# Graph-attention kernel: first adjacency strip started before the weight and layernorm setup, setup scratch moved to other arena regions, last products interleaved with the tail projections

A Trainium2 kernel in raw Bass, reviewed for correctness before it was run.

## The reference

~~~python
import numpy as np
import jax
import jax.numpy as jnp
def _softmax(x, axis=-1):
    return jax.nn.softmax(x, axis=axis)
def _gelu(x):
    return jax.nn.gelu(x, approximate=True)
def _silu(x):
    return jax.nn.silu(x)
def _sigmoid(x):
    return jax.nn.sigmoid(x)
def _layernorm(x, axis=-1, eps=1e-5):
    m = jnp.mean(x, axis=axis, keepdims=True)
    v = jnp.var(x, axis=axis, keepdims=True)
    return (x - m) / jnp.sqrt(v + eps)
def _scatter_add(tgt, idx, src, axis=0):
    return tgt.at[idx].add(src)
def _segment_sum(src, seg, n):
    return jax.ops.segment_sum(src, seg, n)
kernel_name = 'mk_adj_preln_d1_adj_128_a03a24'
def setup_inputs(seed: int = 0):
    np.random.seed(seed)
    _w = jnp.asarray
    def _rec_inputs():
        import jax
        import jax.numpy as jnp
        _gk = jax.random.key(seed)
        x = -0.000929 + 1 * jax.random.normal(jax.random.fold_in(_gk, 1), (8192, 128), jnp.float32)
        _a = jax.random.bernoulli(jax.random.fold_in(_gk, 2), 0.000976562, (8192, 8192))
        _a = jnp.logical_or(_a, jnp.eye(8192, dtype=bool))
        _af = _a.astype(jnp.float32)
        _af = _af * jax.random.uniform(jax.random.fold_in(_gk, 3), (8192, 8192), jnp.float32, 0.05, 1e+09)
        adj = _af
        return x, adj
    x, adj = _rec_inputs()
    def _L0_gnn_setup():
        import jax, jax.numpy as jnp
        import numpy as np
        N, F_IN, F_OUT, H = (8192, 128, 128, 4)
        NEG = -1000000000.0
        key = jax.random.key(seed)
        k1, k2, k3, k4, k5 = jax.random.split(key, 5)
        x = jax.random.normal(k1, (N, F_IN), dtype=jnp.float32)
        edge = jax.random.uniform(k2, (N, N)) < 0.05
        mask = jnp.where(edge, 0.0, NEG).astype(jnp.float32)
        def xavier(k, shape, fan_in, fan_out):
            lim = float(np.sqrt(6.0 / (fan_in + fan_out)))
            return jax.random.uniform(k, shape, minval=-lim, maxval=lim, dtype=jnp.float32)
        W = xavier(k3, (H, F_IN, F_OUT), F_IN, F_OUT)
        a_src = xavier(k4, (H, F_OUT), F_OUT, 1)
        a_tgt = xavier(k5, (H, F_OUT), F_OUT, 1)
        return {'x': x, 'mask': mask, 'W': W, 'a_src': a_src, 'a_tgt': a_tgt}
    _L0_gnn_all = _L0_gnn_setup()
    _L0_gnn_in = {k: v for k, v in _L0_gnn_all.items() if k in ('W', 'a_src', 'a_tgt', )}
    del _L0_gnn_all
    return {
        "x": x,
        "adj": adj,
        "L0_gnn_W": _L0_gnn_in["W"],
        "L0_gnn_a_src": _L0_gnn_in["a_src"],
        "L0_gnn_a_tgt": _L0_gnn_in["a_tgt"],
    }
def reference(x, adj, L0_gnn_W, L0_gnn_a_src, L0_gnn_a_tgt):
    import jax
    import jax.numpy as jnp
    def _L0_gnn_ref(x, mask, W, a_src, a_tgt):
        import jax, jax.numpy as jnp
        import numpy as np
        N, F_IN, F_OUT, H = (8192, 128, 128, 4)
        NEG = -1000000000.0
        proj = jnp.einsum('nf,hfo->hno', x, W)
        s_src = jnp.einsum('hno,ho->hn', proj, a_src)
        s_tgt = jnp.einsum('hno,ho->hn', proj, a_tgt)
        scores = jax.nn.leaky_relu(s_src[:, :, None] + s_tgt[:, None, :], negative_slope=0.2)
        attn = jax.nn.softmax(mask[None, :, :] + scores, axis=1)
        vals = jnp.einsum('hij,hjo->hio', attn, proj)
        vals = vals + x[None, :, :]
        vals = jax.nn.elu(vals)
        return vals.mean(axis=0)
    h = jnp.maximum(_layernorm(x, axis=-1), 0.0)
    x = x + _L0_gnn_ref(h, adj, L0_gnn_W, L0_gnn_a_src, L0_gnn_a_tgt)
    return x
_drawn_inputs = setup_inputs
def setup_inputs(seed=0):
    import zlib
    import numpy as np
    out = dict(_drawn_inputs(seed))
    spreads = {}
    factors = {}
    for name, (base, spread) in spreads.items():
        noise = np.random.default_rng([zlib.crc32(name.encode()), seed]).standard_normal(out[name].shape)
        drawn = base * np.exp(spread * noise) if base else spread * noise
        out[name] = jnp.asarray(drawn.astype(out[name].dtype))
    for name, factor in factors.items():
        out[name] = (out[name] * factor).astype(out[name].dtype)
    return out
~~~

## The kernel before

This version passed the check below.

~~~python
from contextlib import ExitStack
import concourse.bass as bass
from concourse import mybir
P = 128
F32 = mybir.dt.float32
F16 = mybir.dt.float16
FP8 = mybir.dt.float8e5
I32 = mybir.dt.int32
ALU = mybir.AluOpType
ACT = mybir.ActivationFunctionType
AX = mybir.AxisListType
EPS = 1e-5
SLOPE = 0.2
KAPPA = 2.0 ** -5
GAP = 16.5 / KAPPA
UNDERFLOW = 105.0
ROUNDING = 2.0 ** -22
HSCALE = 2.0 ** 12
class Arena:
    def __init__(self, tensor, start=0):
        self.tensor, self.at = tensor, start
    def take(self, dims, dt=F32, size=4):
        count = 1
        for d in dims:
            count *= d
        words = count * size // 4
        assert self.at + words <= self.tensor.shape[1], (self.at, words)
        v = self.tensor[:, self.at:self.at + words]
        self.at += words
        if size != 4:
            v = v.bitcast(dt)
        names = "abcd"[:len(dims)]
        if len(dims) > 1:
            v = v.rearrange("p (" + " ".join(names) + ") -> p " + " ".join(names),
                            **{n: d for n, d in zip(names, dims)})
        return v
def gat_kernel(nc, x, adj, W, a_src, a_tgt, out):
    N, F = x.shape
    H, _, O = W.shape
    NT = N // P
    CH = 8
    NC = NT // CH
    assert F == P and O == P and H * O == 512 and NT % (2 * CH) == 0
    with ExitStack() as ctx:
        def sb(name, shape, dt=F32):
            return ctx.enter_context(nc.sbuf_tensor(name, shape, dt))
        c = dict(N=N, F=F, H=H, O=O, NT=NT, CH=CH, NC=NC)
        c["w_sb"] = sb("w_sb", [P, H, O])
        c["wst"] = sb("wst", [P, 2 * H])
        c["ident"] = sb("ident", [P, P])
        c["ones"] = sb("ones", [P, P])
        c["mean"] = sb("mean", [P, NT])
        c["rstd"] = sb("rstd", [P, NT])
        c["nmr"] = sb("nmr", [P, NT])
        c["flag"] = sb("flag", [1, 1], I32)
        c["arena"] = sb("arena", [P, 52150])
        c["x_t"] = x.rearrange("(t p) f -> p t f", p=P)
        c["out_t"] = out.rearrange("(t p) f -> p t f", p=P)
        c["adj_t"] = adj.rearrange("(t p) j -> p t j", p=P)
        c["psum"] = [ctx.enter_context(nc.psum_tensor(f"ps{b}", [P, 1024], F32)) for b in range(4)]
        peaked_path(nc, ctx, c, W, a_src, a_tgt)
        dense_path(nc, ctx, c)
def peaked_path(nc, ctx, c, W, a_src, a_tgt):
    F, H, O, NT = (c[k] for k in ("F", "H", "O", "NT"))
    w_sb, wst, ident, ones, mean, rstd, nmr, flag = (
        c[k] for k in ("w_sb", "wst", "ident", "ones", "mean", "rstd", "nmr", "flag"))
    x_t, out_t, adj_t = (c[k] for k in ("x_t", "out_t", "adj_t"))
    NP = 4
    PT = NT // NP
    G = 8
    NG = NT // G
    RT = NT // G
    RC = RT * P
    LAST_MAX = 5
    def sem(name):
        return ctx.enter_context(nc.semaphore(name))
    A = Arena(c["arena"])
    acc = A.take([NT, P])
    h4 = A.take([NT, F])
    units = A.take([G, G, RC], FP8, 1)
    U0 = A.at - G * G * RC // 4
    strips = A.take([2, NT, P])
    S0 = A.at - 2 * NT * P
    rowmax = A.take([2, P])
    parts = A.take([2, G, 2, F], F16, 2)
    cert = A.take([2, G + 1])
    hist = A.take([NT, G + 1])
    cmx = A.take([2])
    small = A.take([4])
    bad = A.take([4])
    tot = A.take([NT])
    wsq = A.take([2 * H])
    flag_f = A.take([1])
    B = Arena(c["arena"], U0)
    a_bc = B.take([2, H, O])
    a_w = B.take([2, H, O])
    stats = B.take([NT, 6])
    half = B.take([NT])
    var = B.take([NT])
    D = Arena(c["arena"], S0)
    BT = 4
    x_rows = D.take([2, RT, F])
    stage = D.take([2, RC])
    v = D.take([2, BT, H, O])
    e = D.take([2, H, O])
    s2 = D.take([BT, 2, O])
    s1 = D.take([BT, O])
    osb = D.take([2, RT, O])
    turned_ps = [c["psum"][b][:, :].rearrange("p (t i) -> p t i", i=P) for b in range(2)]
    prod_ps = [c["psum"][2 + b] for b in range(2)]
    proj_ps = [c["psum"][b // 2][:, (b % 2) * 512:(b % 2 + 1) * 512] for b in range(4)]
    s_w = sem("weights_landed")
    s_x = [sem(f"x{i}_landed") for i in range(NP)]
    s_ones = sem("ones_set")
    s_ident = sem("ident_set")
    s_set = sem("setup_vector")
    s_sqrt = sem("setup_sqrt")
    s_stat = sem("layernorm_statistics")
    s_pool = sem("layernorm_steps")
    s_acc0 = sem("acc_cleared")
    s_hi = sem("high_parts")
    s_parts = sem("parts_ready")
    f_kept = sem("cert_kept")
    f_in = [sem(f"strip_piece{i}_landed") for i in range(2 * NP)]
    f_turn = sem("range_turned")
    f_exp = sem("range_exped")
    f_max = sem("half_strip_max")
    f_mt = sem("maxima_turned")
    f_mx = sem("column_max")
    f_nb = sem("bias_ready")
    f_prod = sem("range_product")
    f_acc = sem("range_added")
    w_pe = sem("waited_tensor")
    w_act = sem("waited_scalar")
    w_pool = sem("waited_gpsimd")
    t_x = [sem(f"x_rows{b}_landed") for b in range(2)]
    t_p = sem("tail_projected")
    t_v = sem("tail_v")
    t_e = sem("tail_exp")
    t_u = sem("tail_exp_below_one")
    t_m = sem("tail_elu")
    t_s2 = sem("tail_two_heads")
    t_s1 = sem("tail_head_sum")
    t_o = sem("tail_rows")
    t_out = [sem(f"tail_stored{b}") for b in range(2)]
    g_d = sem("check_vector")
    g_n = sem("check_norms")
    g_b = sem("check_turned")
    def unit(parity, k, r):
        return units[:, k, r, :] if parity == 0 else units[:, r, k, :]
    def order(s, r):
        place = LAST_MAX + 1 if r == G else r + (r > LAST_MAX)
        return (1 + (G + 1) * s + place) % 2
    def strips_of(engine, body, before_products=None):
        def group(g, parity, product, strips_here):
            for k in strips_here:
                body(g, parity, k, k % 2, product, k == G - 1 and isinstance(g, int) and g == NG - 1)
        group(0, 0, False, range(G))
        if before_products:
            before_products()
        with engine.Fori(0, (NG - 2) // 2) as gg:
            group(gg * 2 + 1, 1, True, range(G))
            group(gg * 2 + 2, 0, True, range(G))
        group(NG - 1, 1, True, range(G))
    def tail_of(engine, body):
        with engine.Fori(0, G // 2 - 1) as kk:
            body(kk, True)
        body(G // 2 - 1, False)
    CHECKS = 18
    with nc.Block() as block:
        @block.sync
        def _(sp):
            sp.sem_inc(f_turn, 2 * G)
            sp.dma_start(w_sb[:, :, :], W.rearrange("h f o -> f h o")).then_inc(s_w, 16)
            sp.dma_start(a_bc[:, 0], a_src.partition_broadcast(P)).then_inc(s_w, 16)
            sp.dma_start(a_bc[:, 1], a_tgt.partition_broadcast(P)).then_inc(s_w, 16)
            for i in range(NP):
                sp.dma_start(h4[:, i * PT:(i + 1) * PT, :], x_t[:, i * PT:(i + 1) * PT, :]).then_inc(s_x[i], 16)
            with sp.Fori(0, NT // 2) as ss:
                for q in range(2):
                    for i in range(NP):
                        sp.wait_ge(f_turn, (ss * 2 + q) * G + (i + 1) * (G // NP))
                        sp.dma_start(strips[:, q, i * PT:(i + 1) * PT, :],
                                     adj_t[:, i * PT:(i + 1) * PT, bass.ds((ss * 2 + q) * P, P)]
                                     ).then_inc(f_in[q * NP + i], 16)
            sp.wait_ge(f_turn, (NT + 2) * G)
            for q in range(2):
                sp.dma_start(x_rows[:, q], x_t[:, q * RT:(q + 1) * RT, :]).then_inc(t_x[q], 16)
            def tail(kk, more):
                for q in range(2):
                    sp.wait_ge(t_o, (kk * 2 + q + 1) * (RT // BT))
                    if more:
                        sp.dma_start(x_rows[:, q], x_t[:, bass.ds((kk * 2 + q + 2) * RT, RT), :]).then_inc(t_x[q], 16)
                    sp.dma_start(out_t[:, bass.ds((kk * 2 + q) * RT, RT), :], osb[:, q]).then_inc(t_out[q], 16)
            tail_of(sp, tail)
            for q in range(2):
                sp.wait_ge(t_out[q], 16 * (G // 2 + 1))
        @block.gpsimd
        def _(pool):
            pool.sem_inc(t_out[0], 16)
            pool.sem_inc(t_out[1], 16)
            pool.memset(ones[:, :], 1.0).then_inc(s_ones, 1)
            pool.wait_ge(s_ones, 1)
            pool.affine_select(ident[:, :], ones[:, :], pattern=[[-1, P]], compare_op=ALU.is_equal,
                               fill=0.0, base=0, channel_multiplier=1).then_inc(s_ident, 1)
            pool.sem_inc(f_kept, 2)
            pool.memset(acc, 0.0).then_inc(s_acc0, 1)
            pool.wait_ge(s_stat, 4)
            halves = [slice(0, NT // 2), slice(NT // 2, NT)]
            def spread(a, half_):
                return a[:, half_].unsqueeze(2).to_broadcast([P, NT // 2, F])
            def layernorm_step(i):
                t = halves[i % 2]
                if i >= 2:
                    pool.wait_ge(s_pool, i - 1)
                if i < 2:
                    ins = pool.tensor_tensor(h4[:, t, :], h4[:, t, :], spread(rstd, t), ALU.mult)
                elif i < 4:
                    ins = pool.tensor_tensor(h4[:, t, :], h4[:, t, :], spread(nmr, t), ALU.add)
                else:
                    ins = pool.tensor_scalar(h4[:, t, :], h4[:, t, :], 0.0, HSCALE, ALU.max, ALU.mult)
                ins.then_inc(s_pool, 1)
            def split(g, parity):
                rows = h4[:, bass.ds(g * G, G), :]
                pool.tensor_copy(parts[:, parity, :, 0, :], rows).then_inc(s_hi, 1)
                pool.wait_ge(s_hi, g + 1)
                pool.sem_inc(w_pool, 1)
                pool.tensor_tensor(parts[:, parity, :, 1, :], rows, parts[:, parity, :, 0, :],
                                   ALU.subtract).then_inc(s_parts, 1)
            def strip(g, parity, k, q, product, is_last):
                pool.wait_ge(f_exp, (g * G + k + 1) * G + 2)
                pool.tensor_copy(hist[:, g * G + k, :], cert[:, q, :]).then_inc(f_kept, 1)
                if not product and k < 6:
                    layernorm_step(k)
                if k == 6:
                    if not product:
                        pool.wait_ge(s_pool, 6)
                    split(g, parity)
            strips_of(pool, strip)
            def tail(kk, more):
                for b in range(2 * RT // BT):
                    n = kk * (2 * RT // BT) + b
                    q, at = b * BT // RT, b * BT % RT
                    pool.wait_ge(t_m, (n + 1) * BT + 2)
                    pool.tensor_tensor(s2, v[:, b % 2, :, 0:2, :], v[:, b % 2, :, 2:4, :], ALU.add).then_inc(t_s2, 1)
                    pool.wait_ge(t_s2, n + 3)
                    pool.tensor_tensor(s1, s2[:, :, 0, :], s2[:, :, 1, :], ALU.add).then_inc(t_s1, 1)
                    pool.wait_ge(t_s1, 2 * n + 1)
                    pool.sem_inc(w_pool, 1)
                    pool.tensor_scalar(s1, s1, 1.0 / H, None, ALU.mult).then_inc(t_s1, 1)
                    if at == 0:
                        pool.wait_ge(t_x[q], (kk + 1) * 16)
                        pool.wait_ge(t_out[q], (kk + 1) * 16)
                    pool.wait_ge(t_s1, 2 * n + 2)
                    pool.tensor_tensor(osb[:, q, at:at + BT, :], s1, x_rows[:, q, at:at + BT, :],
                                       ALU.add).then_inc(t_o, 1)
            tail_of(pool, tail)
        @block.tensor
        def _(pe):
            def turn_maxima(s, b):
                pe.wait_ge(f_max, s * 2 + 2)
                for hf in range(2):
                    mm = pe.transpose(turned_ps[b][:, hf, :], rowmax[:, hf, :], ident[:, :])
                mm.then_inc(f_mt, 1)
            def product_part(block01, r, parity, out_ps):
                for part in range(2):
                    for n in range(RC // 512):
                        mm = pe.matmul(out_ps[:, n * 512:(n + 1) * 512], parts[:, parity, r, part, :],
                                       block01[:, n * 512:(n + 1) * 512],
                                       start=(r == 0 and part == 0), stop=(r == G - 1 and part == 1))
                return mm
            def strip(g, parity, k, q, product, is_last):
                s = g * G + k
                pe.wait_ge(f_exp, s * G + 1)
                if product and k == 0:
                    pe.wait_ge(s_parts, g)
                if product:
                    pe.wait_ge(f_acc, s - G + 1)
                    pe.sem_inc(w_pe, 1)
                done = 0
                for r in range(G):
                    while product and done < min(G, r + 2):
                        mm = product_part(unit(parity, k, done), done, 1 - parity, prod_ps[q])
                        done += 1
                        if done == G:
                            mm.then_inc(f_prod, 1)
                    if r == 1:
                        pe.wait_ge(f_mx, s + 1)
                        pe.wait_ge(f_exp, s * G + 2)
                    elif r == G - 1 and not is_last:
                        pe.wait_ge(f_mx, s + 2)
                    elif r > LAST_MAX:
                        pe.wait_ge(f_exp, s * G + r + 2 - (r == G - 1))
                    elif r > 1:
                        pe.wait_ge(f_exp, s * G + r + 1)
                    if r % (G // NP) == 0:
                        pe.wait_ge(f_in[q * NP + r // (G // NP)], (s - q) * 8 + 16)
                    for m in range(RT):
                        mm = pe.transpose(turned_ps[order(q, r)][:, m, :], strips[:, q, r * RT + m, :], ident[:, :])
                    mm.then_inc(f_turn, 1)
                    if r == LAST_MAX and not is_last:
                        pe.wait_ge(f_exp, s * G + LAST_MAX + 2)
                        turn_maxima(s + 1, order(q, G))
            def last_product(k, q):
                pe.wait_ge(f_acc, k + NT - G + 1)
                for r in range(G):
                    mm = product_part(unit(0, k, r), r, 1, prod_ps[q])
                mm.then_inc(f_prod, 1)
            def tail(k):
                pe.wait_ge(f_acc, k + NT - G + 3)
                for m in range(RT):
                    pe.wait_ge(t_v, k * RT + m + 1)
                    pe.matmul(proj_ps[m % 4], stage[:, k % 2, m * P:(m + 1) * P],
                              w_sb[:, :, :].rearrange("f h o -> f (h o)"), start=True, stop=True).then_inc(t_p, 1)
                if k + 2 < G:
                    last_product(k + 2, k % 2)
            pe.wait_ge(s_ident, 1)
            turn_maxima(0, 0)
            strips_of(pe, strip)
            pe.wait_ge(s_parts, NG)
            pe.wait_ge(f_exp, NT * G + 2)
            last_product(0, 0)
            pe.wait_ge(g_d, 1)
            pe.matmul(proj_ps[3][:, 0:2 * H], ones[:, :], wsq[:, :], start=True, stop=True).then_inc(g_n, 1)
            last_product(1, 1)
            pe.wait_ge(g_d, CHECKS - 2)
            pe.transpose(proj_ps[2][0:1, 0:P], bad[:, 0:1], ident[:, :]).then_inc(g_b, 1)
            pe.wait_ge(g_d, CHECKS)
            for k in range(G):
                tail(k)
        @block.scalar
        def _(act):
            def strip(g, parity, k, q, product, is_last):
                s = g * G + k
                act.wait_ge(f_nb, s + 1)
                act.wait_ge(f_kept, s + 1)
                for r in range(G):
                    act.wait_ge(f_turn, s * G + r + 1 + 2 * G)
                    act.sem_inc(w_act, 1)
                    act.activation(unit(parity, k, r), turned_ps[order(q, r)][:, :, :].rearrange("p t i -> p (t i)"),
                                   ACT.Exp, scale=KAPPA, bias=cert[:, q, G:G + 1],
                                   accum_out=cert[:, q, r:r + 1], saturate=False).then_inc(f_exp, 1)
            def tail(kk, more):
                for m in range(2 * RT):
                    n = kk * 2 * RT + m
                    act.wait_ge(t_v, n + 5)
                    act.wait_ge(t_m, n + 1)
                    act.activation(e[:, m % 2], v[:, m // BT % 2, m % BT], ACT.Exp).then_inc(t_e, 1)
                    act.wait_ge(t_e, n + 1)
                    act.activation(e[:, m % 2], e[:, m % 2], ACT.Relu, scale=-1.0, bias=1.0).then_inc(t_u, 1)
            act.sem_inc(f_exp, 2)
            act.wait_ge(s_set, 4)
            act.activation(half[:, :], var[:, :], ACT.Sqrt).then_inc(s_sqrt, 1)
            strips_of(act, strip)
            tail_of(act, tail)
        @block.vector
        def _(dve):
            def strip_max(s, q, landed):
                for hf in range(2):
                    for i in range(NP // 2):
                        dve.wait_ge(f_in[q * NP + hf * NP // 2 + i], landed)
                    dve.tensor_reduce(rowmax[:, hf, :],
                                      strips[:, q, hf * NT // 2:(hf + 1) * NT // 2, :].rearrange("p t c -> p c t"),
                                      AX.X, ALU.max).then_inc(f_max, 1)
            def column_max(s, b, q):
                dve.wait_ge(f_mt, s + 1)
                dve.tensor_reduce(cmx[:, 0:1], turned_ps[b][:, 0:2, :], AX.XY, ALU.max).then_inc(f_mx, 1)
                dve.wait_ge(f_mx, s + 1)
                dve.wait_ge(f_kept, s + 1)
                dve.tensor_scalar(cert[:, q, G:G + 1], cmx[:, 0:1], -KAPPA, None, ALU.mult).then_inc(f_nb, 1)
            def strip(g, parity, k, q, product, is_last):
                s = g * G + k
                if not is_last:
                    strip_max(s + 1, 1 - q, (s + q) * 8 + 16)
                    column_max(s + 1, order(q, G), 1 - q)
                if product:
                    dve.wait_ge(f_prod, s - G + 1)
                    rows = acc[:, k * RT:(k + 1) * RT, :].rearrange("p t i -> p (t i)")
                    dve.scalar_tensor_tensor(rows, prod_ps[q][:, :], 1.0 / HSCALE, rows,
                                             ALU.mult, ALU.add).then_inc(f_acc, 1)
            def last_add(k, q):
                dve.wait_ge(f_prod, k + NT - G + 1)
                dve.scalar_tensor_tensor(stage[:, q, :], prod_ps[q][:, :], 1.0 / HSCALE,
                                         acc[:, bass.ds(k * RT, RT), :].rearrange("p t i -> p (t i)"),
                                         ALU.mult, ALU.add).then_inc(f_acc, 1)
            def tail(kk, more):
                def elu(n, m):
                    dve.wait_ge(t_u, n + 1)
                    tile = v[:, m // BT % 2, m % BT]
                    dve.scalar_tensor_tensor(tile, e[:, m % 2], -1.0, tile, ALU.mult, ALU.max).then_inc(t_m, 1)
                for q in range(2):
                    for mq in range(RT):
                        m = q * RT + mq
                        n = kk * 2 * RT + m
                        dve.wait_ge(t_p, n + 1)
                        if m % BT == 0:
                            dve.wait_ge(t_s2, kk * (2 * RT // BT) + m // BT + 1)
                        dve.scalar_tensor_tensor(v[:, m // BT % 2, m % BT],
                                                 h4[:, n, :].unsqueeze(1).to_broadcast([P, H, O]), 1.0 / HSCALE,
                                                 proj_ps[m % 4].rearrange("p (h o) -> p h o", h=H),
                                                 ALU.mult, ALU.add).then_inc(t_v, 1)
                        if m > 1:
                            elu(n - 2, m - 2)
                    if more:
                        last_add(kk * 2 + q + 2, q)
                for m in range(2 * RT - 2, 2 * RT):
                    elu(kk * 2 * RT + m, m)
            dve.sem_inc(f_acc, 2)
            dve.sem_inc(t_v, 4)
            dve.sem_inc(t_m, 2)
            dve.sem_inc(t_s2, 2)
            dve.wait_ge(s_w, 48)
            for k in range(2):
                ins = dve.tensor_tensor(a_w[:, k], w_sb[:, :, :], a_bc[:, k], ALU.mult)
            ins.then_inc(s_set, 1)
            dve.wait_ge(s_set, 1)
            dve.tensor_reduce(wst[:, :].rearrange("p (k h) -> p k h", k=2), a_w, AX.X, ALU.add).then_inc(s_set, 1)
            dve.wait_ge(s_set, 2)
            dve.tensor_tensor(wsq, wst[:, :], wst[:, :], ALU.mult).then_inc(g_d, 1)
            for i in range(NP):
                dve.wait_ge(s_x[i], 16)
                for t in range(i * PT, (i + 1) * PT):
                    ins = dve.bn_stats(stats[:, t, :], h4[:, t, :])
            ins.then_inc(s_set, 1)
            dve.wait_ge(s_set, 3)
            me, qe, mo, qo = (stats[:, :, i] for i in (1, 2, 4, 5))
            dve.tensor_tensor(mean[:, :], me, mo, ALU.add)
            dve.tensor_tensor(half, me, mo, ALU.subtract)
            dve.tensor_tensor(var, qe, qo, ALU.add).then_inc(s_stat, 1)
            dve.wait_ge(s_stat, 1)
            dve.tensor_scalar(mean[:, :], mean[:, :], 0.5, None, ALU.mult)
            dve.tensor_scalar(var, var, 1.0 / F, EPS, ALU.mult, ALU.add)
            dve.scalar_tensor_tensor(half, half, 0.25, half, ALU.mult, ALU.mult).then_inc(s_stat, 1)
            dve.wait_ge(s_stat, 2)
            dve.tensor_tensor(var, var, half, ALU.add).then_inc(s_set, 1)
            dve.wait_ge(s_sqrt, 1)
            dve.reciprocal(rstd[:, :], half).then_inc(s_stat, 1)
            dve.wait_ge(s_stat, 3)
            dve.scalar_tensor_tensor(nmr[:, :], mean[:, :], -1.0, rstd[:, :], ALU.mult, ALU.mult).then_inc(s_stat, 1)
            strip_max(0, 0, 16)
            column_max(0, 0, 0)
            strips_of(dve, strip, lambda: dve.wait_ge(s_acc0, 1))
            last_add(0, 0)
            dve.wait_ge(f_kept, NT + 2)
            lim, neg, nrm = small[:, 0:1], small[:, 1:2], small[:, 2:3]
            count = [1]
            def done(ins):
                ins.then_inc(g_d, 1)
                count[0] += 1
                dve.wait_ge(g_d, count[0])
            done(dve.tensor_reduce(tot, hist[:, :, 0:G], AX.X, ALU.add))
            done(dve.tensor_scalar(tot, tot, 1.0, None, ALU.not_equal))
            done(dve.tensor_reduce(bad[:, 1:2], tot, AX.X, ALU.max))
            done(dve.tensor_reduce(lim, hist[:, :, G], AX.X, ALU.max))
            done(dve.tensor_reduce(neg, hist[:, :, G], AX.X, ALU.min))
            done(dve.tensor_scalar(neg, neg, -1.0, None, ALU.mult))
            done(dve.tensor_tensor(lim, lim, neg, ALU.max))
            done(dve.tensor_scalar(lim, lim, -ROUNDING / KAPPA, GAP - UNDERFLOW, ALU.mult, ALU.add))
            done(dve.tensor_scalar(lim, lim, 0.0, None, ALU.max))
            done(dve.tensor_tensor(lim, lim, lim, ALU.mult))
            dve.wait_ge(g_n, 1)
            done(dve.tensor_reduce(nrm, proj_ps[3][:, 0:2 * H], AX.X, ALU.max))
            done(dve.tensor_scalar(nrm, nrm, 4.0 * F * 1.02, None, ALU.mult))
            done(dve.tensor_tensor(nrm, nrm, lim, ALU.is_lt))
            done(dve.tensor_scalar(bad[:, 2:3], nrm, -1.0, 1.0, ALU.mult, ALU.add))
            done(dve.tensor_tensor(bad[:, 0:1], bad[:, 1:2], bad[:, 2:3], ALU.max))
            dve.wait_ge(g_b, 1)
            done(dve.tensor_reduce(flag_f[0:1, 0:1], proj_ps[2][0:1, 0:P], AX.X, ALU.max))
            done(dve.tensor_copy(flag[:, :], flag_f[0:1, 0:1]))
            assert count[0] == CHECKS
            last_add(1, 1)
            tail_of(dve, tail)
def dense_path(nc, ctx, c):
    N, H, O, NT, CH, NC = (c[k] for k in ("N", "H", "O", "NT", "CH", "NC"))
    w_sb, wst, ident, rstd, nmr, flag, x_t, out_t, adj_t = (
        c[k] for k in ("w_sb", "wst", "ident", "rstd", "nmr", "flag", "x_t", "out_t", "adj_t"))
    def sem(name):
        return ctx.enter_context(nc.semaphore(name))
    A = Arena(c["arena"])
    h = A.take([NT, P])
    big = A.take([H * NT * P])
    src_all = big.rearrange("p (h t i) -> p h t i", h=H, t=NT)
    proj = big.rearrange("p (t h o) -> p t h o", t=NT, h=H)
    nat = [A.take([CH * P]) for b in range(2)]
    z = A.take([H, CH, P])
    hc = A.take([P])
    hT = A.take([P])
    w_bc = A.take([H, P])
    src_row = A.take([H, P])
    st = A.take([NT, 2 * H])
    smax = A.take([H])
    nsmax = A.take([NC, H])
    csum = A.take([NC, H])
    nmax = A.take([NT, H])
    rsum = A.take([NT, H])
    xrow = A.take([O])
    fin = A.take([O])
    v = A.take([H, O])
    e = A.take([H, O])
    pT = [c["psum"][b][:, :].rearrange("p (c i) -> p c i", i=P) for b in range(2)]
    pW = c["psum"][2][:, 0:512].rearrange("p (h i) -> p h i", h=H)
    pH = c["psum"][2][:, 512:512 + P]
    pO = c["psum"][3][:, 0:512].rearrange("p (h i) -> p h i", h=H)
    d_h0 = sem("d_x_landed")
    d_h = sem("d_h_ready")
    d_wbc = sem("d_wbc")
    d_hc = sem("d_hc_copied")
    d_hps = sem("d_h_turned")
    d_hT = sem("d_hT_copied")
    d_small = sem("d_small_products")
    d_small_out = sem("d_small_products_read")
    d_nat = [sem(f"d_nat{b}_landed") for b in range(2)]
    d_turn = sem("d_adj_turned")
    d_zfree = sem("d_z_free")
    d_u = sem("d_u")
    d_l = sem("d_lrelu")
    d_z = sem("d_z_masked")
    d_s = sem("d_z_shifted")
    d_u2 = sem("d_step_max")
    d_e = sem("d_exp")
    d_comb = sem("d_combine")
    d_combe = sem("d_combine_exp")
    d_v = sem("d_final_sum")
    d_ve = sem("d_final_exp")
    d_f = sem("d_final_steps")
    d_fin = sem("d_final_ready")
    d_x = sem("d_xrow_landed")
    d_out = sem("d_out_stored")
    S1 = NT * NC
    COMB = 4
    FINAL = 4
    def dense(eng, program):
        go = eng.value_load(flag[0:1, 0:1], min_val=0, max_val=1)
        with eng.If(go > 0):
            program(eng)
    def dense_sync(sp):
        sp.dma_start(h, x_t).then_inc(d_h0, 16)
        sp.sem_inc(d_out, 16)
        with sp.Fori(0, NT) as j:
            with sp.Fori(0, NC // 2) as c:
                for b in range(2):
                    n = j * NC + c * 2 + b
                    sp.wait_ge(d_turn, n + 1)
                    sp.dma_start(nat[b].rearrange("p (c j) -> p c j", c=CH),
                                 adj_t[:, bass.ds((c * 2 + b) * CH, CH), bass.ds(j * P, P)]).then_inc(d_nat[b], 16)
        with sp.Fori(0, NT) as t:
            sp.wait_ge(d_fin, t + 1)
            sp.dma_start(xrow, x_t[:, t, :]).then_inc(d_x, 16)
            with sp.Fori(0, NC // 2) as g:
                for b in range(2):
                    n = t * NC + g * 2 + b + S1
                    sp.wait_ge(d_turn, n + 1)
                    sp.dma_start(nat[b], adj_t[:, t, bass.ds((g * 2 + b) * CH * P, CH * P)]).then_inc(d_nat[b], 16)
            sp.wait_ge(d_fin, t + 2)
            sp.dma_start(out_t[:, t, :], fin).then_inc(d_out, 16)
        sp.wait_ge(d_out, (NT + 1) * 16)
    def dense_tensor(pe):
        def turn_h(k):
            pe.wait_ge(d_hc, k + 1)
            pe.transpose(pH, hc, ident[:, :]).then_inc(d_hps, 1)
            pe.wait_ge(d_hT, k + 1)
        def spread_src():
            for hd in range(H):
                mm = pe.matmul(pW[:, hd, :], w_bc[:, hd, :], hT, start=True, stop=True, skip_group_check=True)
            return mm
        def turn_adj(n, b, cycle):
            pe.wait_ge(d_nat[b], (cycle + 1) * 16)
            pe.wait_ge(d_z, n + 1)
            for c in range(CH):
                mm = pe.transpose(pT[b][:, c, :], nat[b][:, c * P:(c + 1) * P], ident[:, :])
            mm.then_inc(d_turn, 1)
        pe.sem_inc(d_turn, 2)
        pe.wait_ge(d_wbc, 1)
        with pe.Fori(0, NT) as t:
            turn_h(t)
            spread_src()
            pe.matmul(pH[:, 0:2 * H], hT, wst[:, :], start=True, stop=True).then_inc(d_small, 1)
        with pe.Fori(0, NT) as j:
            with pe.Fori(0, NC // 2) as c:
                for b in range(2):
                    turn_adj(j * NC + c * 2 + b, b, j * (NC // 2) + c)
        with pe.Fori(0, NT) as t:
            turn_h(t + NT)
            pe.matmul(pW[:, :, :], hT, w_sb[:, :, :].rearrange("f h o -> f (h o)"),
                      start=True, stop=True).then_inc(d_small, 1)
        with pe.Fori(0, NT) as t:
            turn_h(t + 2 * NT)
            spread_src().then_inc(d_small, 1)
            pe.wait_ge(d_v, t + 1)
            for gg in range(NC // 2):
                for b in range(2):
                    g = gg * 2 + b
                    n = t * NC + g + S1
                    turn_adj(n, b, (t + NT) * (NC // 2) + gg)
                    pe.wait_ge(d_e, t * NC + g + 1)
                    for c in range(CH):
                        for hd in range(H):
                            mm = pe.matmul(pO[:, hd, :], z[:, hd, c, :], proj[:, g * CH + c, hd, :],
                                           start=(g == 0 and c == 0 and hd == 0), stop=(g == NC - 1 and c == CH - 1),
                                           skip_group_check=True)
                    mm.then_inc(d_zfree, 1)
    def dense_scalar(act):
        def copy_h(k, t):
            act.copy(hc, h[:, t, :]).then_inc(d_hc, 1)
            act.wait_ge(d_hps, k + 1)
            act.copy(hT, pH).then_inc(d_hT, 1)
            act.wait_ge(d_small, k + 1)
        act.wait_ge(d_h, NT + 1)
        with act.Fori(0, NT) as t:
            copy_h(t, t)
            act.copy(src_all[:, :, t, :], pW[:, :, :])
            act.copy(st[:, t, :], pH[:, 0:2 * H]).then_inc(d_small_out, 1)
        with act.Fori(0, NT) as j:
            with act.Fori(0, NC) as c:
                n = j * NC + c
                act.wait_ge(d_s, n + 1)
                for hd in range(H):
                    ins = act.activation(z[:, hd], z[:, hd], ACT.Exp, bias=nsmax[:, c, hd:hd + 1],
                                         accum_out=csum[:, c, hd:hd + 1])
                ins.then_inc(d_zfree, 1)
            act.wait_ge(d_comb, j * COMB + 2)
            act.activation(nsmax, nsmax, ACT.Exp).then_inc(d_combe, 1)
        with act.Fori(0, NT) as t:
            copy_h(t + NT, t)
            act.wait_ge(d_comb, NT * COMB + t + 2)
        with act.Fori(0, NT) as t:
            copy_h(t + 2 * NT, t)
            act.copy(src_row[:, :, :], pW[:, :, :]).then_inc(d_small_out, 1)
            with act.Fori(0, NC) as g:
                n = t * NC + g + S1
                act.wait_ge(d_s, n + 1)
                act.activation(z[:, :, :, :], z[:, :, :, :], ACT.Exp).then_inc(d_e, 1)
            act.wait_ge(d_v, t + 2)
            act.activation(e[:, :, :], v[:, :, :], ACT.Exp).then_inc(d_ve, 1)
    def dense_vector(dve):
        def scores(n, src, tgt, T):
            dve.wait_ge(d_zfree, n + 1)
            dve.tensor_tensor(z[:, :, :, :], src, tgt, ALU.add).then_inc(d_u, 1)
            dve.wait_ge(d_u, n + 1)
            dve.scalar_tensor_tensor(z[:, :, :, :], z[:, :, :, :], SLOPE, z[:, :, :, :],
                                     ALU.mult, ALU.max).then_inc(d_l, 1)
            dve.wait_ge(d_l, n + 1)
            dve.wait_ge(d_turn, n + 3)
            dve.tensor_tensor(z[:, :, :, :], z[:, :, :, :],
                              T[:, :, :].rearrange("p (g c) i -> p g c i", g=1).to_broadcast([P, H, CH, P]),
                              ALU.add).then_inc(d_z, 1)
            dve.wait_ge(d_z, n + 3)
        dve.wait_ge(d_h0, 16)
        with dve.Fori(0, NT) as t:
            dve.tensor_scalar(h[:, t, :], h[:, t, :], rstd[:, bass.ds(t, 1)], nmr[:, bass.ds(t, 1)],
                              ALU.mult, ALU.add).then_inc(d_h, 1)
        dve.wait_ge(d_h, NT)
        dve.tensor_scalar(h, h, 0.0, None, ALU.max).then_inc(d_h, 1)
        dve.sem_inc(d_z, 2)
        dve.sem_inc(d_zfree, 1)
        dve.sem_inc(d_v, 1)
        dve.sem_inc(d_fin, 1)
        for hd in range(H):
            ins = dve.tensor_copy(w_bc[:, hd, :], wst[:, hd:hd + 1].to_broadcast([P, P]))
        ins.then_inc(d_wbc, 1)
        dve.wait_ge(d_small_out, NT)
        with dve.Fori(0, NT) as j:
            with dve.Fori(0, NC // 2) as cc:
                for b in range(2):
                    c = cc * 2 + b
                    n = j * NC + c
                    scores(n, src_all[:, :, bass.ds(c * CH, CH), :],
                           st[:, j, H:2 * H].unsqueeze(2).unsqueeze(3).to_broadcast([P, H, CH, P]), pT[b])
                    dve.tensor_reduce(smax, z[:, :, :, :].rearrange("p h c i -> p h (c i)"), AX.X,
                                      ALU.max).then_inc(d_u2, 1)
                    dve.wait_ge(d_u2, n + 1)
                    dve.tensor_scalar(nsmax[:, c, :], smax, -1.0, None, ALU.mult).then_inc(d_s, 1)
            dve.wait_ge(d_zfree, j * NC + NC + 1)
            dve.tensor_reduce(nmax[:, j, :], nsmax.rearrange("p c h -> p h c"), AX.X,
                              ALU.min).then_inc(d_comb, 1)
            dve.wait_ge(d_comb, j * COMB + 1)
            dve.scalar_tensor_tensor(nsmax, nsmax, -1.0,
                                     nmax[:, j, :].unsqueeze(1).to_broadcast([P, NC, H]),
                                     ALU.mult, ALU.add).then_inc(d_comb, 1)
            dve.wait_ge(d_combe, j + 1)
            dve.tensor_tensor(csum[:, :, :], csum[:, :, :], nsmax, ALU.mult).then_inc(d_comb, 1)
            dve.wait_ge(d_comb, j * COMB + 3)
            dve.tensor_reduce(rsum[:, j, :], csum[:, :, :].rearrange("p c h -> p h c"), AX.X,
                              ALU.add).then_inc(d_comb, 1)
        dve.wait_ge(d_comb, NT * COMB)
        dve.reciprocal(rsum, rsum).then_inc(d_comb, 1)
        dve.wait_ge(d_comb, NT * COMB + 1)
        with dve.Fori(0, NT) as t:
            dve.wait_ge(d_small, t + NT + 1)
            dve.tensor_tensor(proj[:, t], pW[:, :, :], rsum[:, t, :].unsqueeze(2).to_broadcast([P, H, O]),
                              ALU.mult).then_inc(d_comb, 1)
        with dve.Fori(0, NT) as t:
            dve.wait_ge(d_small_out, t + NT + 1)
            for gg in range(NC // 2):
                for b in range(2):
                    n = t * NC + gg * 2 + b + S1
                    tiles = slice((gg * 2 + b) * CH, (gg * 2 + b + 1) * CH)
                    scores(n, src_row[:, :, :].unsqueeze(2).to_broadcast([P, H, CH, P]),
                           st[:, tiles, H:2 * H].rearrange("p c h -> p h c").unsqueeze(3).to_broadcast([P, H, CH, P]),
                           pT[b])
                    dve.tensor_tensor(z[:, :, :, :], z[:, :, :, :],
                                      nmax[:, tiles, :].rearrange("p c h -> p h c").unsqueeze(3).to_broadcast([P, H, CH, P]),
                                      ALU.add).then_inc(d_s, 1)
            dve.wait_ge(d_zfree, (t + 1) * NC + S1 + 1)
            dve.tensor_tensor(v[:, :, :], pO[:, :, :], h[:, t, :].unsqueeze(1).to_broadcast([P, H, O]),
                              ALU.add).then_inc(d_v, 1)
            dve.wait_ge(d_ve, t + 1)
            dve.tensor_scalar(e[:, :, :], e[:, :, :], 1.0, -1.0, ALU.min, ALU.add).then_inc(d_f, 1)
            dve.wait_ge(d_f, t * FINAL + 1)
            dve.tensor_tensor(v[:, :, :], v[:, :, :], e[:, :, :], ALU.max).then_inc(d_f, 1)
            dve.wait_ge(d_f, t * FINAL + 2)
            dve.tensor_tensor(v[:, 0:2, :], v[:, 0:2, :], v[:, 2:4, :], ALU.add).then_inc(d_f, 1)
            dve.wait_ge(d_f, t * FINAL + 3)
            dve.tensor_tensor(v[:, 0, :], v[:, 0, :], v[:, 1, :], ALU.add).then_inc(d_f, 1)
            dve.wait_ge(d_f, t * FINAL + 4)
            dve.wait_ge(d_x, (t + 1) * 16)
            dve.wait_ge(d_out, (t + 1) * 16)
            dve.scalar_tensor_tensor(fin, v[:, 0, :], 1.0 / H, xrow, ALU.mult, ALU.add).then_inc(d_fin, 1)
    with nc.Block() as block:
        @block.sync
        def _(sp):
            dense(sp, dense_sync)
        @block.tensor
        def _(pe):
            dense(pe, dense_tensor)
        @block.scalar
        def _(act):
            dense(act, dense_scalar)
        @block.vector
        def _(dve):
            dense(dve, dense_vector)
_INS = ["x", "adj", "L0_gnn_W", "L0_gnn_a_src", "L0_gnn_a_tgt"]
def kernel(**inputs):
    import numpy as np
    import concourse.bacc as bacc
    from concourse.bass_utils import run_bass_kernel_spmd
    nc = bacc.Bacc("TRN2", target_bir_lowering=False, num_devices=1)
    arrays, args = {}, []
    for name in _INS:
        a = np.ascontiguousarray(inputs[name])
        arrays[f"in_{name}"] = a
        args.append(nc.dram_tensor(f"in_{name}", a.shape, mybir.dt.from_np(a.dtype), kind="ExternalInput").ap())
    shape = inputs["x"].shape
    args.append(nc.dram_tensor("out", shape, F32, kind="ExternalOutput").ap())
    gat_kernel(nc, *args)
    r = run_bass_kernel_spmd(nc, [arrays], core_ids=[0])
    return r.results[0]["out"]
~~~

## The change

The change shortens the start and the tail of the peaked path. Strip 0 of the adjacency is fetched and processed before the weights and x are needed. The layernorm statistics, square root and reciprocal run inside the first strip, and the setup scratch moves out of `units`, which strip 0 now writes early, into `acc` and `parts`. In the tail, the eight parts of each remaining product are issued between the eight projection matmuls instead of after them, so TensorE has work while VectorE drains the projections.

~~~diff
--- before.py
+++ after.py
@@ -77,12 +77,12 @@
     A = Arena(c["arena"])
     acc = A.take([NT, P])
     h4 = A.take([NT, F])
     units = A.take([G, G, RC], FP8, 1)
-    U0 = A.at - G * G * RC // 4
     strips = A.take([2, NT, P])
     S0 = A.at - 2 * NT * P
     rowmax = A.take([2, P])
+    PARTS = A.at
     parts = A.take([2, G, 2, F], F16, 2)
     cert = A.take([2, G + 1])
     hist = A.take([NT, G + 1])
     cmx = A.take([2])
@@ -90,14 +90,15 @@
     bad = A.take([4])
     tot = A.take([NT])
     wsq = A.take([2 * H])
     flag_f = A.take([1])
-    B = Arena(c["arena"], U0)
+    B = Arena(c["arena"])
     a_bc = B.take([2, H, O])
     a_w = B.take([2, H, O])
-    stats = B.take([NT, 6])
-    half = B.take([NT])
-    var = B.take([NT])
+    L = Arena(c["arena"], PARTS)
+    stats = L.take([NT, 6])
+    half = L.take([NT])
+    var = L.take([NT])
     D = Arena(c["arena"], S0)
     BT = 4
     x_rows = D.take([2, RT, F])
     stage = D.take([2, RC])
@@ -170,20 +171,23 @@
     with nc.Block() as block:
         @block.sync
         def _(sp):
             sp.sem_inc(f_turn, 2 * G)
+            def strip(s, q):
+                for i in range(NP):
+                    sp.wait_ge(f_turn, s * G + (i + 1) * (G // NP))
+                    sp.dma_start(strips[:, q, i * PT:(i + 1) * PT, :],
+                                 adj_t[:, i * PT:(i + 1) * PT, bass.ds(s * P, P)]).then_inc(f_in[q * NP + i], 16)
+            strip(0, 0)
             sp.dma_start(w_sb[:, :, :], W.rearrange("h f o -> f h o")).then_inc(s_w, 16)
             sp.dma_start(a_bc[:, 0], a_src.partition_broadcast(P)).then_inc(s_w, 16)
             sp.dma_start(a_bc[:, 1], a_tgt.partition_broadcast(P)).then_inc(s_w, 16)
             for i in range(NP):
                 sp.dma_start(h4[:, i * PT:(i + 1) * PT, :], x_t[:, i * PT:(i + 1) * PT, :]).then_inc(s_x[i], 16)
-            with sp.Fori(0, NT // 2) as ss:
+            strip(1, 1)
+            with sp.Fori(1, NT // 2) as ss:
                 for q in range(2):
-                    for i in range(NP):
-                        sp.wait_ge(f_turn, (ss * 2 + q) * G + (i + 1) * (G // NP))
-                        sp.dma_start(strips[:, q, i * PT:(i + 1) * PT, :],
-                                     adj_t[:, i * PT:(i + 1) * PT, bass.ds((ss * 2 + q) * P, P)]
-                                     ).then_inc(f_in[q * NP + i], 16)
+                    strip(ss * 2 + q, q)
             sp.wait_ge(f_turn, (NT + 2) * G)
             for q in range(2):
                 sp.dma_start(x_rows[:, q], x_t[:, q * RT:(q + 1) * RT, :]).then_inc(t_x[q], 16)
             def tail(kk, more):
@@ -203,15 +207,17 @@
             pool.wait_ge(s_ones, 1)
             pool.affine_select(ident[:, :], ones[:, :], pattern=[[-1, P]], compare_op=ALU.is_equal,
                                fill=0.0, base=0, channel_multiplier=1).then_inc(s_ident, 1)
             pool.sem_inc(f_kept, 2)
+            pool.wait_ge(s_set, 2)
             pool.memset(acc, 0.0).then_inc(s_acc0, 1)
-            pool.wait_ge(s_stat, 4)
             halves = [slice(0, NT // 2), slice(NT // 2, NT)]
             def spread(a, half_):
                 return a[:, half_].unsqueeze(2).to_broadcast([P, NT // 2, F])
             def layernorm_step(i):
                 t = halves[i % 2]
+                if i == 0:
+                    pool.wait_ge(s_stat, 4)
                 if i >= 2:
                     pool.wait_ge(s_pool, i - 1)
                 if i < 2:
                     ins = pool.tensor_tensor(h4[:, t, :], h4[:, t, :], spread(rstd, t), ALU.mult)
@@ -311,10 +317,12 @@
                 for m in range(RT):
                     pe.wait_ge(t_v, k * RT + m + 1)
                     pe.matmul(proj_ps[m % 4], stage[:, k % 2, m * P:(m + 1) * P],
                               w_sb[:, :, :].rearrange("f h o -> f (h o)"), start=True, stop=True).then_inc(t_p, 1)
-                if k + 2 < G:
-                    last_product(k + 2, k % 2)
+                    if k + 2 < G:
+                        mm = product_part(unit(0, k + 2, m), m, 1, prod_ps[k % 2])
+                        if m == G - 1:
+                            mm.then_inc(f_prod, 1)
             pe.wait_ge(s_ident, 1)
             turn_maxima(0, 0)
             strips_of(pe, strip)
             pe.wait_ge(s_parts, NG)
@@ -339,8 +347,11 @@
                     act.sem_inc(w_act, 1)
                     act.activation(unit(parity, k, r), turned_ps[order(q, r)][:, :, :].rearrange("p t i -> p (t i)"),
                                    ACT.Exp, scale=KAPPA, bias=cert[:, q, G:G + 1],
                                    accum_out=cert[:, q, r:r + 1], saturate=False).then_inc(f_exp, 1)
+                if not product and k == 0:
+                    act.wait_ge(s_set, 4)
+                    act.activation(half[:, :], var[:, :], ACT.Sqrt).then_inc(s_sqrt, 1)
             def tail(kk, more):
                 for m in range(2 * RT):
                     n = kk * 2 * RT + m
                     act.wait_ge(t_v, n + 5)
@@ -348,10 +359,8 @@
                     act.activation(e[:, m % 2], v[:, m // BT % 2, m % BT], ACT.Exp).then_inc(t_e, 1)
                     act.wait_ge(t_e, n + 1)
                     act.activation(e[:, m % 2], e[:, m % 2], ACT.Relu, scale=-1.0, bias=1.0).then_inc(t_u, 1)
             act.sem_inc(f_exp, 2)
-            act.wait_ge(s_set, 4)
-            act.activation(half[:, :], var[:, :], ACT.Sqrt).then_inc(s_sqrt, 1)
             strips_of(act, strip)
             tail_of(act, tail)
         @block.vector
         def _(dve):
@@ -372,8 +381,13 @@
                 s = g * G + k
                 if not is_last:
                     strip_max(s + 1, 1 - q, (s + q) * 8 + 16)
                     column_max(s + 1, order(q, G), 1 - q)
+                if not product and k == 0:
+                    dve.wait_ge(s_sqrt, 1)
+                    dve.reciprocal(rstd[:, :], half).then_inc(s_stat, 1)
+                    dve.wait_ge(s_stat, 3)
+                    dve.scalar_tensor_tensor(nmr[:, :], mean[:, :], -1.0, rstd[:, :], ALU.mult, ALU.mult).then_inc(s_stat, 1)
                 if product:
                     dve.wait_ge(f_prod, s - G + 1)
                     rows = acc[:, k * RT:(k + 1) * RT, :].rearrange("p t i -> p (t i)")
                     dve.scalar_tensor_tensor(rows, prod_ps[q][:, :], 1.0 / HSCALE, rows,
@@ -408,8 +422,10 @@
             dve.sem_inc(f_acc, 2)
             dve.sem_inc(t_v, 4)
             dve.sem_inc(t_m, 2)
             dve.sem_inc(t_s2, 2)
+            strip_max(0, 0, 16)
+            column_max(0, 0, 0)
             dve.wait_ge(s_w, 48)
             for k in range(2):
                 ins = dve.tensor_tensor(a_w[:, k], w_sb[:, :, :], a_bc[:, k], ALU.mult)
             ins.then_inc(s_set, 1)
@@ -432,14 +448,8 @@
             dve.tensor_scalar(var, var, 1.0 / F, EPS, ALU.mult, ALU.add)
             dve.scalar_tensor_tensor(half, half, 0.25, half, ALU.mult, ALU.mult).then_inc(s_stat, 1)
             dve.wait_ge(s_stat, 2)
             dve.tensor_tensor(var, var, half, ALU.add).then_inc(s_set, 1)
-            dve.wait_ge(s_sqrt, 1)
-            dve.reciprocal(rstd[:, :], half).then_inc(s_stat, 1)
-            dve.wait_ge(s_stat, 3)
-            dve.scalar_tensor_tensor(nmr[:, :], mean[:, :], -1.0, rstd[:, :], ALU.mult, ALU.mult).then_inc(s_stat, 1)
-            strip_max(0, 0, 16)
-            column_max(0, 0, 0)
             strips_of(dve, strip, lambda: dve.wait_ge(s_acc0, 1))
             last_add(0, 0)
             dve.wait_ge(f_kept, NT + 2)
             lim, neg, nrm = small[:, 0:1], small[:, 1:2], small[:, 2:3]
~~~

## The check

The check is the build for the chip, then a run in the instruction-level simulator with its race detector on. The run must end, and the outputs must be finite and agree with the reference within bounds. The ways it can end:

A. it passes
B. a data race: two accesses to the same memory (SBUF, PSUM or DRAM) that nothing orders, a PSUM bank conflict among them
C. a semaphore race: a wait that different increments can meet, or an increment or clear that is not ordered with a wait and can change what the wait sees
D. deadlock or hang: instructions wait on each other for ever, whether the build finds the cycle, the simulator stops, or the run times out
E. NaN or inf turns up in an output or on the way
F. wrong values: finite, but they differ from the reference by more than the check allows
G. a read of memory that was never written or still holds another tile's data, or an access out of bounds
H. the build refuses the kernel: no space, an operand or instruction that the hardware rules do not allow, or a check of the builder such as low-precision accumulation
I. the chip stops the program with an error

## The review, before the run

Constants: NT=64, G=RT=8, NP=4, RC=1024, LAST_MAX=5.

**Scratch over `acc`.** `B = Arena(c["arena"])` puts `a_bc` at words 0..1024 and `a_w` at 1024..2048, inside `acc` (0..8192). The only early writer of `acc` is the Pool memset, now behind `pool.wait_ge(s_set, 2)`. The second `s_set` increment rides on the reduce that reads `a_w`. Both multiplies that read `a_bc` precede it, and the DMAs precede those through `s_w` 48. VectorE first adds into `acc` after `s_acc0`. Safe.

**Scratch over `parts`.** PARTS = 49408. `stats`, `half` and `var` take 512 words, up to 49920, inside the parity-0 half of `parts` (49408..50432); `rowmax` ends at 49408. The first writer of `parts` is `split(0, 0)` at k=6. Pool has by then passed `pool.wait_ge(s_stat, 4)` in `layernorm_step(0)`. `s_stat` 4 follows the reciprocal, which follows `s_sqrt`, so ScalarE's read of `var` and write of `half` are behind it too. Safe.

**Startup deadlock.** This place deserves the least trust, since four engines were reordered.
- SP: the waits of `strip(0, 0)` and `strip(1, 1)` reach at most 16, met by its own `sem_inc(f_turn, 2 * G)`. The loop from 1 covers strips 2..63, and the final wait of 528 equals 16 + 64·8.
- VectorE: `column_max(0, 0, 0)` needs `f_mt` 1 and `f_kept` 1. Pool's `sem_inc(f_kept, 2)` stands before its new `s_set` wait, so there is no cycle.
- VectorE then does the setup, which needs only DMAs, and reaches `s_set` 4 before strip 0. `strip_max(1)` brings `f_max` to 4.
- TensorE in strip 0 at r=5 waits for `f_exp` 7 (2 initial plus five exps) and `f_max` 4, then gives `f_mt` 2. ScalarE's exps need `f_nb` 1 and `f_turn`, not the square root.
- VectorE finishes `column_max(1)`, so `f_mx` is 2, before `dve.wait_ge(s_sqrt, 1)`. TensorE's r=7 wait on `f_mx` 2 therefore passes, ScalarE ends its eight exps and runs the square root with `s_set` already 4.
- Pool copies `cert` for strip 0 before it waits on `s_stat` 4, so `f_kept` reaches 3 for strip 2. All chains close.

**Guards of the moved code.** `not product and k == 0` holds only in group 0, called once with integers. So `s_sqrt` gets 1 and `s_stat` gets 4 increments, as before.

**Strip buffers.** SP refills piece 0 for strip 2 at `f_turn` 18. That comes after TensorE's r=1 wait on `f_mx` 1, hence after `strip_max(0)` read it. `rowmax` is rewritten only after `f_mt` 1.

**Tail.** The old `last_product(k+2)` waited for `f_acc` (k+2)+57 = k+59. The wait at the head of `tail(k)` is also k+59, which is 2 + 56 + (k+1) adds. So `prod_ps[k % 2]` has been read before `product_part` restarts it.
- `stage[:, k % 2]` is overwritten by `last_add(k+2)` after `f_prod`. That increment sits on the last matmul of m=7, after the m=7 projection, so all eight reads of `stage` precede it.
- Projections use `psum[0..1]`, one bank each; products use `psum[2..3]`. The open accumulation group shares no bank with the `start=True` projections.
- m runs over RT=8 and the parts over G=8, so each part is issued once, with start at r=0 and stop at r=7.
- TensorE's `t_v` wait at m needs only adds up to n−4, so VectorE can always advance before waiting on `f_prod`. k+2<8 gives products 2..7, matching VectorE's six adds under `more`.

**Other points.** Arithmetic and dtypes are unchanged. `half` and `var` are written before they are read. The arena still ends at 52133 of 52150. Square root now falls between exps, which only costs table switches. `bass.ds` with a plain integer was already used in `last_add`.

Chances: A 92%, B 3%, C 1%, D 2%, E 0.3%, F 0.7%, G 0.4%, H 0.5%, I 0.1%.
Forecast: A

## The result

The version passed the check.

## An earlier try

An earlier version of this change deadlocked:

~~~text
DeadlockException: Deadlock detected!
simulate(): machine quiescent with 23 timeline(s) still parked — deadlock:
  core 0 I-224: parked on SemWait { wait: SyncWait { sync_type: semaphore, id: 124, ant_name: Some("range_exped"), wait_mode: sem_ge_imm, wait_value: Some(10), wait_reg: None }, receive_overhead_ns: 35 }
  core 0 I-226: parked on DeviceAcquire { device: Engine { engine: Pool, component: WAIT_STAGE }, role: OTHER, parts: DeviceParts { mask: 65535, mode: 0 } }
  core 0 I-228: parked on DeviceAcquire { device: Engine { engine: Pool, component: WAIT_STAGE }, role: OTHER, parts: DeviceParts { mask: 65535, mode: 0 } }
  core 0 I-229: parked on DeviceAcquire { device: Engine { engine: Pool, component: WAIT_STAGE }, role: OTHER, parts: DeviceParts { mask: 65535, mode: 0 } }
  core 0 I-231: parked on DeviceAcquire { device: Engine { engine: Pool, component: WAIT_STAGE }, role: OTHER, parts: DeviceParts { mask: 65535, mode: 0 } }
  core 0 I-233: parked on DeviceAcquire { device: Engine { engine: Pool, component: WAIT_STAGE }, role: OTHER, parts: DeviceParts { mask: 65535, mode: 0 } }
[cut]
~~~

From that version to this one:

~~~diff
--- before.py
+++ after.py
@@ -382,6 +382,11 @@
                 if not is_last:
                     strip_max(s + 1, 1 - q, (s + q) * 8 + 16)
                     column_max(s + 1, order(q, G), 1 - q)
+                if not product and k == 0:
+                    dve.wait_ge(s_sqrt, 1)
+                    dve.reciprocal(rstd[:, :], half).then_inc(s_stat, 1)
+                    dve.wait_ge(s_stat, 3)
+                    dve.scalar_tensor_tensor(nmr[:, :], mean[:, :], -1.0, rstd[:, :], ALU.mult, ALU.mult).then_inc(s_stat, 1)
                 if product:
                     dve.wait_ge(f_prod, s - G + 1)
                     rows = acc[:, k * RT:(k + 1) * RT, :].rearrange("p t i -> p (t i)")
@@ -444,10 +449,6 @@
             dve.scalar_tensor_tensor(half, half, 0.25, half, ALU.mult, ALU.mult).then_inc(s_stat, 1)
             dve.wait_ge(s_stat, 2)
             dve.tensor_tensor(var, var, half, ALU.add).then_inc(s_set, 1)
-            dve.wait_ge(s_sqrt, 1)
-            dve.reciprocal(rstd[:, :], half).then_inc(s_stat, 1)
-            dve.wait_ge(s_stat, 3)
-            dve.scalar_tensor_tensor(nmr[:, :], mean[:, :], -1.0, rstd[:, :], ALU.mult, ALU.mult).then_inc(s_stat, 1)
             strips_of(dve, strip, lambda: dve.wait_ge(s_acc0, 1))
             last_add(0, 0)
             dve.wait_ge(f_kept, NT + 2)
~~~

## Which parts matter

Each of these was run through the same check:

- the change without its part at lines 179 to 208 (from `with sp.Fori(0, NT // 2) as ss:`) of the kernel before: failed with a data race ("RaceCondition: Single-core race (core 0) / WRITE(arena) without proper synchronization with prior op WRITE(arena) which is Pool instruction #8, but this WRITE is only synchronized with Pool instructions through #4. The current op is SDMA packets on HWDGE queue of SP (qSPDynamicHW) engines 0,1,2,3,4,5,6,7,8,9,10,11,12,13,14,15 (#5 on engine 0). / Prior Instruction I-213 :  PL Memset out=[dt.float32@arena_set:[[52150, 128], [1, 8192]]] mode=Const constant=0  update:S[acc_cleared]++1")
- the change without its part at lines 343 to 353 (from `def tail(kk, more):`) of the kernel before: passed the check
- the change without its part at lines 376 to 441 (from `if product:`) of the kernel before: deadlocked ("DeadlockException: Deadlock detected! / simulate(): machine quiescent with 23 timeline(s) still parked — deadlock: /   core 0 I-224: parked on SemWait { wait: SyncWait { sync_type: semaphore, id: 124, ant_name: Some("range_exped"), wait_mode: sem_ge_imm, wait_value: Some(10), wait_reg: None }, receive_overhead_ns: 35 }")

## Why

**The square root's place on VectorE.** This is the riskiest part, and two runs decide it.

In the passing version ScalarE runs strip 0's eight exps first and then the square root. VectorE runs `strip_max(0, 0, 16)`, `column_max(0, 0, 0)` and the setup. Strip 0's body then gives `strip_max(1)` and `column_max(1)`, and only after those comes `dve.wait_ge(s_sqrt, 1)`. Everything the eight exps need from VectorE is therefore raised before VectorE stops.

The earlier try differed only in having that wait, with the reciprocal and `nmr` steps behind it, before `strips_of`.
- VectorE, in code order: strip 0's maxima, setup, the `s_sqrt` wait, then `strip_max(1)`. While it waited, `f_max` stayed at 2.
- TensorE, in code order: ranges 0 to 5 of strip 0, then `turn_maxima(1)`, which waits for `f_max` 4, then range 6. It stopped with `f_turn` at 16 + 6 = 22.
- ScalarE, in code order: six exps, then the exp of range 6, which waits for `f_turn` 23, and later the square root.

VectorE waited for ScalarE's square root, ScalarE for TensorE's range 6, and TensorE for VectorE's `strip_max(1)`. `f_exp` stood at 2 + 6 = 8. Pool's strip 0 wait asks for (0 + 0 + 1)·8 + 2 = 10, the printed `wait_value: Some(10)` on `range_exped`. The waits of the other three engines are not in the printed lines, so the cycle itself is read from the code.

Leaving out VectorE's whole part (376 to 441) deadlocks on the same printed wait, through a shorter cycle. VectorE waits on `s_sqrt` before `column_max(0)`, while ScalarE waits on `f_nb` 1 before its first exp.

Leaving out ScalarE's part (343 to 353) passed. VectorE's new order is also safe with the square root up front. ScalarE's move needs VectorE's, and not the reverse.

**Scratch in `acc`.** `a_bc` and `a_w` fill words 0 to 2048, inside the `acc` that Pool clears. `pool.wait_ge(s_set, 2)` holds the memset until the reduce has read `a_w`. The part 179 to 208 holds this wait. Without it the detector reported an SP DMA writing `arena` unordered with the memset of words 0 to 8192. In the peaked path the only SP DMAs into those words are the two `a_bc` loads. That part also holds the SP loop change and the removal of Pool's early `s_stat` wait, which the run does not test apart.

The wait's place matters too. It follows `pool.sem_inc(f_kept, 2)`. Put before it, Pool would wait for a setup that VectorE reaches only after `column_max(0)`, which needs `f_kept` 1 (not run).

**Scratch in `parts`.** `stats`, `half` and `var` fill words 49408 to 49920. `split(0, 0)` is the first writer of `parts`. Pool reaches it at k = 6, after `pool.wait_ge(s_stat, 4)` at k = 0, which follows the last read of `half`. No run isolates this.

**Tail.** `tail(k)` waits for `f_acc` k + 59, the value the old `last_product(k + 2)` asked for, so `prod_ps[k % 2]` has been read. `f_prod` rides on part 7, issued after projection 7, so `last_add` cannot overwrite `stage` early. An increment on an earlier part would release VectorE before the product is complete (not run). The passing run and the run without ScalarE's part, which also passed, cover this part; no run tests it alone.

**Not settled.** No timing is printed, so the gain is unknown. Nothing shows whether the run entered the dense path.

## On a chip

Nothing shown is a run on a chip, so neither the saved time nor the chip's results are known. The code now puts `ACT.Sqrt` between exps, and the Trainium skill's "ScalarE: Activation LUTs" gives about 2.7 µs for each switch of table set and a loose error budget for sqrt; whether the simulator models either is not shown.

## The review in hindsight

The forecast was right. The step that decided it is "VectorE finishes `column_max(1)`, so `f_mx` is 2, before `dve.wait_ge(s_sqrt, 1)`". The earlier try broke exactly this order. The review chose the startup as the place that deserves the least trust and followed SP, VectorE, TensorE, ScalarE and Pool through strip 0 with real values: `f_exp` 7, `f_max` 4, `f_mt` 2.

It also saw that Pool's `sem_inc(f_kept, 2)` must stand before the new `s_set` wait. It put the safety of `acc` on `pool.wait_ge(s_set, 2)`, and the run without the part that holds this line failed with a race on that region.

The tail was closed by comparing the old wait's value with the new one, both k + 59, and by placing the `f_prod` increment after projection 7. The passing run agrees, though none tests the tail alone. No real flaw is visible.

## What to carry to other kernels

When setup work moves inside a software pipeline, list what the other engines need from the moved wait's engine before the awaited increment can happen, and check that all of it comes earlier in that engine's code. Here the same wait deadlocked before strip 0's body and passed after the next strip's maxima. When scratch moves into another buffer, find that buffer's first writer on every engine, clears included, and make it wait for the last read of the scratch.
